# A change to a kernel

A Trainium2 kernel in raw Bass. Each change is traced through the code before it is run; then its result is given, and at the end why.

## The inputs

The reference program's inputs, by name, type and shape:

~~~text
x: float32 [6250, 256]
src: int32 [206250]
dst: int32 [206250]
L0_gnn_W: float32 [256, 256]
L0_gnn_b: float32 [256]
L0_gnn_mag_w: float32 [1, 256]
L0_gnn_mag_b: float32 [1]
L0_gnn_attn_w: float32 [1, 512]
L0_mix_Wq: float32 [4, 256, 256]
L0_mix_Wk: float32 [4, 256, 256]
L0_mix_Wv: float32 [4, 256, 256]
L0_mix_Wo: float32 [4, 256, 256]
L0_mix_bo: float32 [4, 256]
L0_mix_ln1_g: float32 [4, 256]
L0_mix_ln1_b: float32 [4, 256]
L0_mix_W1: float32 [4, 256, 1024]
L0_mix_b1: float32 [4, 1024]
L0_mix_W2: float32 [4, 1024, 256]
L0_mix_b2: float32 [4, 256]
L0_mix_ln2_g: float32 [4, 256]
L0_mix_ln2_b: float32 [4, 256]
L0_ffn_W_ih: float32 [1024, 256]
L0_ffn_W_hh: float32 [1024, 256]
L0_ffn_b_ih: float32 [1024]
L0_ffn_b_hh: float32 [1024]
L0_ffn_W_lin: float32 [2, 256]
L0_ffn_b_lin: float32 [2]
L0_ffn_fw_att: float32 [1, 256]
L0_ffn_bw_att: float32 [1, 256]
~~~

## The kernel

This version passes the check below. Parts that the changes do not touch are left out, as marked.

~~~python
from contextlib import ExitStack
import concourse.bass as bass
from concourse import mybir
from concourse.alu_op_type import AluOpType as ALU
ACT = mybir.ActivationFunctionType
AX = mybir.AxisListType
F32 = mybir.dt.float32
I32 = mybir.dt.int32
BF16 = mybir.dt.bfloat16
ds = bass.ds
N = 6250
D = 256
R = 125
NT = N // R
KC = D // 128
SR = 2 * R
# ... lines 17 to 20 left out
NSTEP = NS - 1
UB, UC = 6, 11
HW = D + 2
EW = D + 3
DEPTH, HEADS, DH, FF = 4, 8, 32, 1024
# ... lines 26 to 33 stand in the diff
def steps(eng, step):
    step(0, 0, (0, 0, 0), first=True)
    with eng.Fori(0, NSTEP // NSLOT - 1) as i:
        for j in range(1, NSLOT + 1):
            s = i * NSLOT + j
# ... lines 39 to 44 left out
    first = layer * (NSTEP * (UB + UC)) + nth * n + (2 * U0 + which * NSTEP * UB)
    per = NSTEP // NSLOT
    upto = layer * (per * (UB + UC)) + (rnd + 1) * n + (which * per * UB + (U0 if slot >= 2 else 0))
    return slot, first, n, upto
def gps_kernel(nc, x, src, dst, gnn_w, gnn_b, mag_b, attn_w, wq, wk, wv, wo, bo, g1, b1n, w1, b1, w2, b2,
# ... lines 50 to 56 stand in the diff
    def bcast(ap, n):
        return ap.partition_broadcast(n)
    top = ExitStack()
    with top:
        def sem(name):
            return top.enter_context(nc.semaphore(name))
        def sb(ctx, name, shape, dt=F32):
            return ctx.enter_context(nc.sbuf_tensor(name, shape, dt))
        def ps(ctx, name, shape=(128, 512)):
            return ctx.enter_context(nc.psum_tensor(name, list(shape), F32))
        idn = sb(top, "idn", [128, 128])
# ... lines 68 to 75 left out
        s_load = sem("s_load")
        s_dve, s_act, s_pool = sem("s_dve"), sem("s_act"), sem("s_pool")
        s_eps = sem("s_eps")
        n_z, n_pt, n_zt = sem("n_z"), sem("n_pt"), sem("n_zt")
        s_var, s_sd = sem("s_var"), sem("s_sd")
        def row_stats(dve, rows, i):
            dve.bn_stats(bst[:, 0, :], rows).then_inc(s_dve, 1)
# ... lines 83 to 87 left out
            dve.tensor_copy(mv[:, ds(i, 1), :], agg[:, 0:1, :]).then_inc(s_dve, 1)
# ... lines 89 to 94 left out
        def rstd_dve(dve):
            dve.nop().then_inc(s_var, 1)
            dve.wait_ge(s_sd, 1)
            dve.sem_inc(s_sd, -1)
# ... lines 99 to 112 stand in the diff
            y = sb(mid, "y", [R, NT, D])
            with ExitStack() as ctx:
                wg = sb(ctx, "wg", [128, KC, D + 1])
                gb = sb(ctx, "gb", [R, D])
# ... lines 117 to 119 left out
                zt = sb(ctx, "zt_g", [128, 2, KC, R])
# ... lines 121 to 125 left out
                pt = [ps(ctx, f"pt_g{b}") for b in range(2)]
                ph = [ps(ctx, f"ph_g{b}") for b in range(2)]
                g_ph, g_h, g_hf = (sem(f"g_{n}") for n in ("ph", "h", "hf"))
                g_ss, g_sig, g_row, g_st = sem("g_ss"), sem("g_sig"), sem("g_row"), [sem("g_st0"), sem("g_st1")]
                block = ctx.enter_context(nc.Block())
                @block.sync
                def _(sp):
                    loads = [(y[:], x.rearrange("(i p) c -> p i c", p=R)), (idn[:], ident), (nid[:], node_id),
                             (wg[:], gnn_w.rearrange("(k p) n -> p k n", p=128)), (gb[:], bcast(gnn_b, R)),
                             (asb[:, 0, :], bcast(attn_w[0, 0:D], R)), (asb[:, 1, :], bcast(attn_w[0, D:2 * D], R)),
                             (magb[:], bcast(mag_b, R))]
                    for to, frm in loads:
                        sp.dma_start(to, frm).then_inc(s_load, 16)
                    sp.wait_ge(s_load, 16 * len(loads))
                    sp.sem_inc(s_load, -(16 * len(loads)))
                    sp.nop().then_inc(g_hf, 1)
                    with sp.Fori(0, NT // 2) as i:
                        for b in range(2):
                            sp.wait_ge(g_row, 1)
                            sp.sem_inc(g_row, -1)
                            sp.dma_start(node_tab[ds(i * SR + b * R, R), :], hrow[:, b, :]).then_inc(g_st[b], 16)
                @block.tensor
                def _(pe):
                    with pe.Fori(0, NT // 2) as i:
                        for b in range(2):
                            pe.wait_ge(n_z, 1)
                            pe.sem_inc(n_z, -1)
                            for k in range(KC):
                                t = pe.transpose(pt[b][:, k * R:(k + 1) * R], z[:, b, k * 128:(k + 1) * 128], idn[0:R, 0:R])
# ... lines 155 to 157 left out
                            for k in range(KC):
                                m = pe.matmul(ph[b][0:R, 0:D + 1], zt[:, b, k, :], wg[:, k, :], start=(k == 0), stop=(k == KC - 1))
                            m.then_inc(g_ph, 1)
                @block.scalar
                def _(act):
# ... lines 163 to 165 left out
                    with act.Fori(0, NT // 2) as i:
                        for b in range(2):
                            act.wait_ge(n_pt, 1)
                            act.sem_inc(n_pt, -1)
                            act.activation(zt[:, b].rearrange("p k r -> p (k r)"), pt[b][:, 0:KC * R], ACT.Copy).then_inc(n_zt, 1)
                            act.wait_ge(g_h, 1)
                            act.sem_inc(g_h, -1)
                            act.activation(junk[:], tile_of(x1, i * 2 + b), ACT.Square, accum_out=ss[:, ds(i * 2 + b, 1)])
                            act.activation(mg[:, ds(i * 2 + b, 1)], ph[b][0:R, D:D + 1], ACT.Identity, bias=magb[:]).then_inc(g_hf, 1)
# ... lines 175 to 180 left out
                def _(dve):
# ... lines 182 to 184 left out
                    with dve.Fori(0, NT) as i:
                        row_stats(dve, tile_of(y, i), i)
                    rstd_dve(dve)
                    dve.nop().then_inc(g_hf, 1)
                    with dve.Fori(0, NT // 2) as i:
                        for b in range(2):
                            t = i * 2 + b
                            dve.tensor_scalar(z[:, b, :], tile_of(y, t), mv[:, ds(t, 1), 0], rs[:, ds(t, 1)],
# ... lines 193 to 229 left out
            with ExitStack() as ctx:
# ... lines 231 to 244 left out
                def edge_gather(pool, place):
                    s, c0, n, _ = place
# ... lines 247 to 254 left out
                def edge_max(dve, place):
                    s, c0, n, upto = place
# ... lines 257 to 283 left out
                def edge_sum(dve, place):
                    s, c0, n, _ = place
# ... lines 286 to 301 left out
                def edge_store(sp, place):
                    s, c0, n, _ = place
# ... lines 304 to 335 left out
                kn, kt_, za, zt = (sb(ctx, n, [128, KC]) for n in ("kn", "kt", "za", "zt_m"))
# ... lines 337 to 408 left out
                def _(sp):
# ... lines 410 to 417 left out
                    with sp.Fori(0, DEPTH) as layer:
                        def one(ap):
                            return ap[ds(layer, 1)].rearrange("a b -> (a b)")
                        loads = [(wab[:, i], w[ds(layer, 1)].rearrange("a (k p) n -> p (a k) n", p=128)) for i, w in enumerate((wq, wk, wv, wo))]
# ... lines 422 to 642 left out
                def _(dve):
# ... lines 644 to 724 left out
                    def pass_b(s, b, unit, first=False, last=False):
# ... lines 726 to 734 left out
                        def q_norm():
# ... lines 736 to 738 left out
                            dve.tensor_reduce(qsum[:], v, AX.X, ALU.add).then_inc(s_dve, 1)
# ... lines 740 to 744 left out
                            dve.tensor_tensor(flat(qn[:]).rearrange("p (h d) -> p h d", d=DH), v,
                                              qrc[:].unsqueeze(2).broadcast_to([R, 2 * HEADS, DH]), ALU.mult).then_inc(m_qn, 1)
# ... lines 747 to 770 left out
                    with dve.Fori(0, NT) as i:
                        row_stats(dve, tile_of(y, i), i)
                    dve.nop().then_inc(m_zf, 1)
                    dve.nop().then_inc(m_res, 1)
                    with dve.Fori(0, DEPTH) as layer:
                        current.append(layer)
# ... lines 777 to 779 left out
                        dve.reciprocal(zt[:], za[:]).then_inc(s_dve, 1)
                        dve.wait_ge(s_dve, 1)
                        dve.sem_inc(s_dve, -1)
                        for k in range(KC):
                            a = dve.scalar_tensor_tensor(cx[:, k, :], cx[:, k, :], zt[:, k:k + 1], blk[:], ALU.mult, ALU.mult)
# ... lines 785 to 796 left out
            with ExitStack() as ctx:
                lastb, lposb, mtb = (sb(ctx, n, [R, R]) for n in ("lastb", "lposb", "mtb"))
                tails = sb(ctx, "tails", [R, D + 1])
# ... lines 800 to 810 left out
                us = sb(ctx, "us", [R, D + 1])
                ss = sb(ctx, "ss_t", [R, NT])
                un, th, f1, f2 = (sb(ctx, n, [R, NT]) for n in ("un", "th_t", "f1", "f2"))
                junk = sb(ctx, "junk_t", [R, D])
# ... lines 815 to 842 stand in the diff
                    sp.wait_ge(t_in, 16 * len(loads))
                    sp.sem_inc(t_in, -(16 * len(loads)))
                    sp.nop().then_inc(t_go, 1)
                    with sp.Fori(0, NT // 2) as i:
                        for b in range(2):
                            sp.wait_ge(t_hrf[b], 1)
                            sp.sem_inc(t_hrf[b], -1)
                            sp.dma_start(hr[:, b, :], node_tab[ds(i * SR + b * R, R), :]).then_inc(t_hr[b], 16)
                    with sp.Fori(0, NT // 2) as i:
                        for b in range(2):
                            sp.wait_ge(t_xf[b], 1)
                            sp.sem_inc(t_xf[b], -1)
                            sp.dma_start(xt[:, b, :], x[ds(i * SR + b * R, R), :]).then_inc(t_x[b], 16)
                    with sp.Fori(0, NT // 2) as i:
# ... lines 857 to 863 stand in the diff
                    pool.sem_inc(t_pst, -1)
                    with pool.Fori(0, NT // 2) as i:
                        for b in range(2):
                            pool.wait_ge(t_rowf[b], 1)
                            pool.sem_inc(t_rowf[b], -1)
                            pool.tensor_copy(tidx[:, b:b + 1], psti[:, ds(i * 2 + b, 1)]).then_inc(s_pool, 1)
# ... lines 870 to 875 left out
                    with pool.Fori(0, NT // 2) as i:
                        for b in range(2):
                            pool.wait_ge(t_erf[b], 1)
                            pool.sem_inc(t_erf[b], -1)
                            pool.tensor_copy(tidx[:, b:b + 1], endi[:, ds(i * 2 + b, 1)]).then_inc(s_pool, 1)
# ... lines 881 to 885 left out
                def _(pe):
                    with pe.Fori(0, NT):
                        pe.wait_ge(t_w, 1)
                        pe.sem_inc(t_w, -1)
                        pe.transpose(p_w[0:R, 0:R], wgt[:], idn[0:R, 0:R]).then_inc(t_pw, 1)
                        pe.wait_ge(t_wt, 1)
                        pe.sem_inc(t_wt, -1)
                        pe.matmul(p_s[0:R, 0:D + 1], wt[:], tails[:], start=True, stop=True).then_inc(t_ps, 1)
                    with pe.Fori(0, NT // 2):
                        for b in range(2):
                            pe.wait_ge(n_z, 1)
                            pe.sem_inc(n_z, -1)
                            for k in range(KC):
                                t = pe.transpose(p_t[b][:, k * R:(k + 1) * R], z[:, b, k * 128:(k + 1) * 128], idn[0:R, 0:R])
# ... lines 900 to 908 stand in the diff
                def _(act):
                    with act.Fori(0, NT // 2) as i:
                        for b in range(2):
                            act.wait_ge(t_mm, 1)
# ... lines 913 to 921 left out
                            act.activation(junk[:], tile_of(x1, i * 2 + b), ACT.Square, accum_out=ss[:, ds(i * 2 + b, 1)]).then_inc(t_sq, 1)
# ... lines 923 to 928 left out
                    act.activation(th[:], f2[:], ACT.Tanh).then_inc(t_un, 1)
                    rstd_act(act)
                    with act.Fori(0, NT // 2):
                        for b in range(2):
                            act.wait_ge(n_pt, 1)
                            act.sem_inc(n_pt, -1)
                            act.activation(zt[:, b].rearrange("p k r -> p (k r)"), p_t[b][:, 0:KC * R], ACT.Copy).then_inc(n_zt, 1)
                @block.vector
                def _(dve):
                    dve.wait_ge(t_go, 1)
                    dve.sem_inc(t_go, -1)
                    dve.tensor_tensor(cmp[:], lastb[:].unsqueeze(1).broadcast_to([R, NT, R]), nid[:].unsqueeze(2).broadcast_to([R, NT, R]),
# ... lines 941 to 943 left out
                    dve.tensor_reduce(pst[:], cmp[:], AX.X, ALU.add).then_inc(s_dve, 1)
# ... lines 945 to 950 left out
                    for b in range(2):
                        dve.nop().then_inc(t_rowf[b], 1)
                    with dve.Fori(0, NT // 2) as i:
                        for b in range(2):
                            dve.wait_ge(t_row[b], (i + 1) * 16)
                            dve.tensor_scalar(rjunk[:, b, :], row[:, b, :], nid[:, ds(i * 2 + b, 1)], 0.0, ALU.is_le, ALU.add,
                                              accum_out=endp[:, ds(i * 2 + b, 1)]).then_inc(t_rowf[b], 1)
# ... lines 958 to 960 left out
                    dve.scalar_tensor_tensor(endp[:], pst[:], float(EC), endp[:], ALU.mult, ALU.add).then_inc(s_dve, 1)
# ... lines 962 to 967 left out
                    for b in range(2):
                        dve.nop().then_inc(t_erf[b], 1)
                        dve.nop().then_inc(t_hrf[b], 1)
                    def weights(t, b, got):
                        dve.tensor_scalar(msk[:, b, :], lastb[:], nid[:, ds(t, 1)], None, ALU.is_equal).then_inc(s_dve, 1)
                        dve.wait_ge(s_dve, 1)
                        dve.sem_inc(s_dve, -1)
                        dve.scalar_tensor_tensor(msk[:, b, :], lposb[:], endp[:, ds(t, 1)], msk[:, b, :], ALU.is_lt, ALU.mult).then_inc(s_dve, 1)
                        dve.wait_ge(s_dve, 1)
                        dve.sem_inc(s_dve, -1)
                        dve.tensor_scalar(msk[:, b, :], msk[:, b, :], 1.0, BIG, ALU.subtract, ALU.mult).then_inc(s_dve, 1)
                        dve.wait_ge(s_dve, 1)
                        dve.sem_inc(s_dve, -1)
                        dve.tensor_tensor(mm[:, b, :], mtb[:], msk[:, b, :], ALU.add).then_inc(s_dve, 1)
# ... lines 982 to 1001 left out
                    def merge(t, b):
# ... lines 1003 to 1007 left out
                        dve.tensor_scalar(c[:, b, 7:8], us[:, D:D + 1], c[:, b, 6:7], 1e-10, ALU.mult, ALU.add).then_inc(s_dve, 1)
# ... lines 1009 to 1013 left out
                        dve.tensor_tensor(c[:, b, 4:5], er[:, b, D + 2:D + 3], nid[:, ds(t, 1)], ALU.is_equal).then_inc(s_dve, 1)
                        dve.wait_ge(s_dve, 1)
                        dve.sem_inc(s_dve, -1)
                        dve.tensor_tensor(c[:, b, 7:8], c[:, b, 7:8], c[:, b, 4:5], ALU.mult).then_inc(s_dve, 1)
                        dve.wait_ge(s_dve, 1)
                        dve.sem_inc(s_dve, -1)
                        dve.tensor_tensor(c[:, b, 7:8], c[:, b, 7:8], c[:, b, 6:7], ALU.mult).then_inc(s_dve, 1)
                        dve.wait_ge(s_dve, 1)
                        dve.sem_inc(s_dve, -1)
                        dve.scalar_tensor_tensor(tile_of(x1, t), us[:, 0:D], c[:, b, 7:8], hr[:, b, 0:D], ALU.mult, ALU.add).then_inc(t_u, 1)
                        dve.wait_ge(t_sq, 1)
                        dve.sem_inc(t_sq, -1)
                        dve.nop().then_inc(t_erf[b], 1)
                        dve.nop().then_inc(t_hrf[b], 1)
                    weights(0, 0, 16)
                    with dve.Fori(0, NT // 2 - 1) as i:
# ... lines 1030 to 1041 left out
                    dve.nop().then_inc(t_th, 1)
# ... lines 1043 to 1047 left out
                    dve.tensor_tensor(f1[:], f1[:], th[:], ALU.mult).then_inc(s_dve, 1)
                    dve.wait_ge(s_dve, 1)
                    dve.sem_inc(s_dve, -1)
                    dve.tensor_tensor(un[:], un[:], f1[:], ALU.mult).then_inc(s_dve, 1)
                    dve.wait_ge(s_dve, 1)
                    dve.sem_inc(s_dve, -1)
                    dve.tensor_scalar(f2[:], un[:], 1e-8, None, ALU.add).then_inc(s_dve, 1)
# ... lines 1055 to 1059 left out
                    dve.tensor_scalar(f2[:], f2[:], 0.95, 1.0, ALU.mult, ALU.subtract).then_inc(s_dve, 1)
# ... lines 1061 to 1065 left out
                    dve.tensor_tensor(f2[:], f2[:], un[:], ALU.mult).then_inc(s_dve, 1)
                    dve.wait_ge(s_dve, 1)
                    dve.sem_inc(s_dve, -1)
                    dve.scalar_tensor_tensor(f1[:], f2[:], 1.0, f1[:], ALU.add, ALU.mult).then_inc(s_dve, 1)
                    dve.wait_ge(s_dve, 1)
                    dve.sem_inc(s_dve, -1)
                    for b in range(2):
                        dve.nop().then_inc(t_xf[b], 1)
                    with dve.Fori(0, NT // 2) as i:
                        for b in range(2):
                            t = i * 2 + b
                            dve.scalar_tensor_tensor(tile_of(x1, t), tile_of(x1, t), f1[:, ds(t, 1)], tile_of(y, t), ALU.mult, ALU.add).then_inc(s_dve, 1)
                            dve.wait_ge(s_dve, 1)
                            dve.sem_inc(s_dve, -1)
                            dve.wait_ge(t_x[b], 16)
                            dve.sem_inc(t_x[b], -16)
                            dve.tensor_tensor(tile_of(x1, t), tile_of(x1, t), xt[:, b, :], ALU.add).then_inc(s_dve, 1)
                            dve.wait_ge(s_dve, 1)
                            dve.sem_inc(s_dve, -1)
# ... lines 1085 to 1095 stand in the diff
                        dve.tensor_scalar(z[:, b, :], tile_of(x1, t), mv[:, ds(t, 1), 0], rs[:, ds(t, 1)],
                                          ALU.subtract, ALU.mult).then_inc(n_z, 1)
                    def projected(b):
                        dve.wait_ge(t_st[b], 16)
                        dve.sem_inc(t_st[b], -16)
# ... lines 1101 to 1107 stand in the diff
                        normed(i * 2 + 1, 1)
                        projected(0)
                        normed(i * 2 + 2, 0)
                        projected(1)
                    normed(NT - 1, 1)
                    projected(0)
                    projected(1)
                    for b in range(2):
# ... lines 1116 to 1225 stand in the diff
                    dve.memset(cell[:, :, :, 1:4:2], 1.0).then_inc(s_dve, 1)
                    dve.wait_ge(s_dve, 1)
# ... lines 1228 to 1294 stand in the diff
            fb = sb(ctx, "fb", [128, 2, KC])
            gl, l0, ones = (sb(ctx, n, [128, 250]) for n in ("gl", "l0", "ones"))
            wv_ = sb(ctx, "wv_", [128, KC, 250])
            tl = sb(ctx, "tl", [128, KC])
            ot = sb(ctx, "ot", [R, 2, D])
            p_l = [ps(ctx, f"p_l{b}") for b in range(2)]
            p_r = [ps(ctx, f"p_r{b}") for b in range(2)]
            o_in, o_go, o_pe, o_l, o_l0, o_f, o_t, o_pt, o_out, o_lf = (sem(f"o_{n}") for n in ("in", "go", "pe", "l", "l0", "f", "t", "pt", "out", "lf"))
            o_st = [sem("o_st0"), sem("o_st1")]
            block = ctx.enter_context(nc.Block())
            TS_ = 250
            NB = N // TS_
            @block.sync
            def _(sp):
                with nc.allow_non_contiguous_dma(reason="small parameters"):
                    loads = [(wl[:, :, l], wlin[l].rearrange("(k p) -> p k", p=128)) for l in range(2)] + [(bl[:], bcast(blin, 128))]
                    loads += [(fb[:, 0, :], fwa[0].rearrange("(k p) -> p k", p=128)), (fb[:, 1, :], bwa[0].rearrange("(k p) -> p k", p=128))]
                    for to, frm in loads:
                        sp.dma_start(to, frm).then_inc(o_in, 16)
                sp.wait_ge(o_in, 16 * len(loads))
                sp.sem_inc(o_in, -(16 * len(loads)))
                sp.nop().then_inc(o_go, 1)
                with sp.Fori(0, NT // 2) as i:
                    for b in range(2):
                        sp.wait_ge(o_out, 1)
                        sp.sem_inc(o_out, -1)
                        sp.dma_start(out[ds(i * SR + b * R, R), :], ot[:, b, :]).then_inc(o_st[b], 16)
# ... lines 1322 to 1324 left out
            def _(pe):
                pe.wait_ge(o_pe, 1)
                pe.sem_inc(o_pe, -1)
                with pe.Fori(0, NB) as i:
                    pe.wait_ge(o_lf, 1)
                    pe.sem_inc(o_lf, -1)
                    for l in range(2):
                        for k in range(KC):
                            m = pe.matmul(p_l[l][:, 0:TS_], wl[:, k, l:l + 1].broadcast_to([128, 128]), hist[:, k, ds(i * TS_, TS_)],
                                          start=(k == 0), stop=(k == KC - 1))
                    m.then_inc(o_l, 1)
                with pe.Fori(0, NT // 2):
                    for b in range(2):
                        pe.wait_ge(o_t, 1)
                        pe.sem_inc(o_t, -1)
                        for k in range(KC):
                            t = pe.transpose(p_r[b][0:R, k * 128:(k + 1) * 128], wv_[:, k, b * R:(b + 1) * R], idn[:])
                        t.then_inc(o_pt, 1)
            @block.scalar
            def _(act):
                with act.Fori(0, NB):
# ... lines 1346 to 1349 left out
            def _(dve):
# ... lines 1351 to 1355 left out
                dve.tensor_scalar(wl[:], wl[:], 0.5, None, ALU.mult).then_inc(s_dve, 1)
# ... lines 1357 to 1361 left out
                dve.nop().then_inc(o_pe, 1)
                dve.nop().then_inc(o_lf, 1)
                with dve.Fori(0, NB) as i:
                    cols = ds(i * TS_, TS_)
                    dve.wait_ge(o_l0, 1)
                    dve.sem_inc(o_l0, -1)
                    dve.scalar_tensor_tensor(gl[:, 0:TS_], p_l[1][:, 0:TS_], bl[:, 1:2], l0[:, 0:TS_], ALU.add, ALU.is_gt).then_inc(s_dve, 1)
                    dve.wait_ge(s_dve, 1)
                    dve.sem_inc(s_dve, -1)
                    dve.nop().then_inc(o_lf, 1)
                    for k in range(KC):
                        h = hist[:, k, cols]
# ... lines 1374 to 1393 left out
                with dve.Fori(0, NT // 2) as i:
                    cols = ds(i * TS_, TS_)
# ... lines 1396 to 1448 left out
~~~

## The check

Each version is built for the chip and then run in the instruction-level simulator with its race detector on. The run must end, and the outputs must be finite and agree with the reference within bounds. A version can fail by a data race, a semaphore race, a deadlock, NaN or inf, wrong values, a read of memory that it has not written, or a refusal by the build. The simulator fills memory that was never written with NaN and refuses most reads of bytes that still belong to an earlier tile.

## Change 1, to the kernel above

~~~diff
--- before.py
+++ after.py
@@ -26,8 +26,10 @@
 U0 = (EC - DEPTH * NSTEP * (UB + UC)) // 2
 assert 0 < U0 <= UC and 2 * U0 + DEPTH * NSTEP * (UB + UC) == EC and NSTEP % NSLOT == 0
 FC = FF // 128
-U = 25
+HB = (2, 3)
+TS = sum(HB)
 G4 = 4 * D
+GT = G4 // 128
 BIG = 1e30
 QK_SCALE = float(DH) ** -0.25
 EPS = 1e-5
@@ -50,7 +52,7 @@
                g2, b2n, wih, whh, bih, bhh, wlin, blin, fwa, bwa, ident, diag, node_id, tail_pos, out):
     node_tab = nc.dram_tensor("node_tab", (N, HW), F32).ap()
     edge_tab = nc.dram_tensor("edge_tab", (E, EW), F32).ap()
-    xp_tab = nc.dram_tensor("xp_tab", (N, G4), F32).ap()
+    xp_tab = nc.dram_tensor("xp_tab", (NT, 128, R * GT), F32).ap()
     edge_pj = edge_tab.rearrange("(p j) c -> p j c", j=EC)
     dst_pj = dst.rearrange("(p j) -> p j", j=EC)
     src_pj = src.rearrange("(p j) -> p j", j=EC)
@@ -99,14 +101,6 @@
             dve.reciprocal(rs[:], sd[:]).then_inc(s_dve, 1)
             dve.wait_ge(s_dve, 1)
             dve.sem_inc(s_dve, -1)
-        def scale_gates(dve, rows, f):
-            for r in rows:
-                v = r.rearrange("p (q c) -> p q c", q=4)
-                for c0, c1 in ((0, 64), (96, 160), (192, 256)):
-                    a = dve.tensor_scalar(v[:, :, c0:c1], v[:, :, c0:c1], f, None, ALU.mult)
-                a.then_inc(s_dve, 1)
-                dve.wait_ge(s_dve, 1)
-                dve.sem_inc(s_dve, -1)
         def tile_of(buf, i, n=1):
             return buf[:, ds(i, n), :].rearrange("p a c -> p (a c)")
         with ExitStack() as mid:
@@ -815,28 +809,30 @@
                 xt = sb(ctx, "xt", [R, 2, D])
                 z = sb(ctx, "z_t", [R, 2, D])
                 zt = sb(ctx, "zt_t", [128, 2, KC, R])
-                wi = sb(ctx, "wi", [128, KC, G4])
-                bi, bi2 = sb(ctx, "bi", [R, G4]), sb(ctx, "bi2", [R, G4])
-                xo = sb(ctx, "xo", [R, 2, G4])
+                wi_, wi = sb(ctx, "wi_", [128, KC, G4]), sb(ctx, "wi", [128, KC, GT, 128])
+                gb, gb2, gsc = (sb(ctx, n, [128, GT]) for n in ("gb_", "gb2", "gsc"))
+                xo = sb(ctx, "xo", [128, 2, R, GT])
                 p_w, p_s = ps(ctx, "p_w"), ps(ctx, "p_s")
+                p_x = [ps(ctx, f"p_x{b}") for b in range(4)]
                 p_t = [ps(ctx, f"p_tt{b}") for b in range(2)]
-                p_x = [ps(ctx, f"p_x{b}") for b in range(4)]
                 t_in, t_go, t_pst, t_end = sem("t_in"), sem("t_go"), sem("t_pst"), sem("t_end")
                 t_row, t_rowf = [sem("t_row0"), sem("t_row1")], [sem("t_rowf0"), sem("t_rowf1")]
                 t_er, t_erf = [sem("t_er0"), sem("t_er1")], [sem("t_erf0"), sem("t_erf1")]
                 t_hr, t_hrf = [sem("t_hr0"), sem("t_hr1")], [sem("t_hrf0"), sem("t_hrf1")]
                 t_mm, t_w, t_pw, t_wt, t_ps, t_u, t_sq = (sem(f"t_{n}") for n in ("mm", "w", "pw", "wt", "ps", "u", "sq"))
                 t_un, t_th = sem("t_un"), sem("t_th")
-                t_x, t_xf = [sem("t_x0"), sem("t_x1")], [sem("t_xf0"), sem("t_xf1")]
                 t_px, t_xo = sem("t_px"), sem("t_xo")
                 t_st = [sem("t_st0"), sem("t_st1")]
+                t_x, t_xf = [sem("t_x0"), sem("t_x1")], [sem("t_xf0"), sem("t_xf1")]
                 block = ctx.enter_context(nc.Block())
                 @block.sync
                 def _(sp):
                     ends = edge_pj[:, EC - 1, :]
                     loads = [(lastb[:], bcast(ends[:, D + 2], R)), (mtb[:], bcast(ends[:, D + 1], R)), (lposb[:], bcast(tail_pos, R)),
-                             (tails[:], ends[:, 0:D + 1]), (wi[:], wih.rearrange("(k p) n -> p k n", p=128)),
-                             (bi[:], bcast(bih, R)), (bi2[:], bcast(bhh, R))]
+                             (tails[:], ends[:, 0:D + 1]), (wi_[:], wih.rearrange("(k p) n -> p k n", p=128))]
+                    for q in range(4):
+                        for g, v in ((gb, bih), (gb2, bhh)):
+                            loads.append((g[32 * q:32 * q + 32, :], v[q * D:(q + 1) * D].rearrange("(c r) -> r c", c=GT)))
                     with nc.allow_non_contiguous_dma(reason="one float per partition's last edge"):
                         for to, frm in loads:
                             sp.dma_start(to, frm).then_inc(t_in, 16)
@@ -857,7 +853,8 @@
                         for b in range(2):
                             sp.wait_ge(t_xo, 1)
                             sp.sem_inc(t_xo, -1)
-                            sp.dma_start(xp_tab[ds(i * SR + b * R, R), :], xo[:, b, :]).then_inc(t_st[b], 16)
+                            sp.dma_start(xp_tab[ds(i * 2 + b, 1)].rearrange("a p n -> (a p) n"),
+                                         xo[:, b].rearrange("p t c -> p (t c)")).then_inc(t_st[b], 16)
                 @block.gpsimd
                 def _(pool):
                     pool.wait_ge(t_pst, 1)
@@ -900,9 +897,9 @@
                             t.then_inc(n_pt, 1)
                             pe.wait_ge(n_zt, 1)
                             pe.sem_inc(n_zt, -1)
-                            for h in range(2):
+                            for c in range(GT):
                                 for k in range(KC):
-                                    m = pe.matmul(p_x[2 * b + h][0:R, :], zt[:, b, k, :], wi[:, k, h * 512:(h + 1) * 512],
+                                    m = pe.matmul(p_x[2 * b + c // 4][:, (c % 4) * R:(c % 4 + 1) * R], wi[:, k, c, :], zt[:, b, k, :],
                                                   start=(k == 0), stop=(k == KC - 1))
                             m.then_inc(t_px, 1)
                 @block.scalar
@@ -1085,11 +1082,24 @@
                             dve.nop().then_inc(t_xf[b], 1)
                             row_stats(dve, tile_of(x1, t), t)
                     rstd_dve(dve)
-                    dve.tensor_tensor(bi[:], bi[:], bi2[:], ALU.add).then_inc(s_dve, 1)
-                    dve.wait_ge(s_dve, 1)
-                    dve.sem_inc(s_dve, -1)
-                    scale_gates(dve, [bi[:]], 0.5)
-                    scale_gates(dve, [wi[:, k, :] for k in range(KC)], 0.5)
+                    dve.memset(gsc[:], 0.5).then_inc(s_dve, 1)
+                    dve.wait_ge(s_dve, 1)
+                    dve.sem_inc(s_dve, -1)
+                    dve.memset(gsc[:, 2:6:3], 1.0).then_inc(s_dve, 1)
+                    dve.wait_ge(s_dve, 1)
+                    dve.sem_inc(s_dve, -1)
+                    dve.tensor_tensor(gb[:], gb[:], gb2[:], ALU.add).then_inc(s_dve, 1)
+                    dve.wait_ge(s_dve, 1)
+                    dve.sem_inc(s_dve, -1)
+                    dve.tensor_tensor(gb[:], gb[:], gsc[:], ALU.mult).then_inc(s_dve, 1)
+                    for k in range(KC):
+                        v_ = wi_[:, k, :].rearrange("p (q c r) -> p c q r", q=4, c=GT)
+                        for n in range(GT):
+                            a = dve.tensor_scalar(wi[:, k, n, :].rearrange("p (q r) -> p q r", q=4), v_[:, n], 1.0 if n in (2, 5) else 0.5,
+                                                  None, ALU.mult)
+                    a.then_inc(s_dve, 1)
+                    dve.wait_ge(s_dve, 2)
+                    dve.sem_inc(s_dve, -2)
                     for b in range(2):
                         dve.nop().then_inc(t_st[b], 16)
                     def normed(t, b):
@@ -1101,7 +1111,9 @@
                         dve.wait_ge(t_px, 1)
                         dve.sem_inc(t_px, -1)
                         for h in range(2):
-                            a = dve.tensor_tensor(xo[:, b, h * 512:(h + 1) * 512], p_x[2 * b + h][0:R, :], bi[:, h * 512:(h + 1) * 512], ALU.add)
+                            a = dve.tensor_tensor(xo[:, b, :, 4 * h:4 * h + 4].rearrange("p t c -> p c t"),
+                                                  p_x[2 * b + h][:, 0:4 * R].rearrange("p (c t) -> p c t", c=4),
+                                                  gb[:, 4 * h:4 * h + 4].unsqueeze(2).broadcast_to([128, 4, R]), ALU.add)
                         a.then_inc(t_xo, 1)
                     normed(0, 0)
                     with dve.Fori(0, NT // 2 - 1) as i:
@@ -1116,110 +1128,134 @@
                         dve.wait_ge(t_st[b], 16)
                         dve.sem_inc(t_st[b], -16)
         with ExitStack() as ctx:
-            hist_ = sb(ctx, "hist", [128, KC, U + N])
-            hist = hist_[:, :, U:]
+            hist_ = sb(ctx, "hist", [128, KC, HB[1] + N])
+            hist = hist_[:, :, HB[1]:]
             with ExitStack() as sub:
                 wh = sb(sub, "wh", [128, KC, G4])
-                xb = sb(sub, "xb", [128, 2, D])
-                pick = sb(sub, "pick", [128, U, 128])
-                ring = sb(sub, "ring", [128, 2 * U, KC])
-                gs = sb(sub, "gs", [128, 2, D])
-                cell = sb(sub, "cell", [128, 2, KC, 6])
+                xq = [sb(sub, f"xq{h}", [128, HB[h], GT]) for h in range(2)]
+                ring = sb(sub, "ring", [128, TS, KC])
+                cell = sb(sub, "cell", [128, TS, KC, 6])
                 og, tc = sb(sub, "og", [128, 2, KC]), sb(sub, "tc", [128, 2, KC])
                 cj = sb(sub, "cj", [128, KC, 4])
-                NA = 3 * 32
-                parts = ((0, NA), (NA, 2 * NA), (2 * NA, D))
-                p_g = [[ps(sub, f"p_g{b}{n}") for n in range(3)] for b in range(2)]
+                part_of = ((0, 3), (3, 6), (6, 8))
+                p_g = [[ps(sub, f"p_g{h}{n}") for n in range(3)] for h in range(2)]
+                p_f = ps(sub, "p_f")
                 l_in, l_z, l_go, l_pe = sem("l_in"), sem("l_z"), sem("l_go"), sem("l_pe")
                 l_x, l_xf = [sem("l_x0"), sem("l_x1")], [sem("l_xf0"), sem("l_xf1")]
-                l_g, l_t = [sem(f"l_g{n}") for n in range(3)], [sem(f"l_t{n}") for n in range(3)]
+                l_g = [sem(f"l_g{n}") for n in range(3)]
                 l_o = sem("l_o")
-                l_s, l_c, l_tc, l_h = ([sem(f"l_{n}{k}") for k in range(KC)] for n in ("s", "c", "tc", "h"))
+                l_s, l_c, l_h = ([sem(f"l_{n}{k}") for k in range(KC)] for n in ("s", "c", "h"))
+                l_tc = sem("l_tc")
                 l_hist, l_half = sem("l_hist"), sem("l_half")
                 block = sub.enter_context(nc.Block())
-                IT = N // (2 * U)
+                IT = N // TS
+                PER = R // TS
+                def place(s):
+                    return (0, s) if s < HB[0] else (1, s - HB[0])
+                def gate_at(h, u, n):
+                    c0, c1 = part_of[n]
+                    return p_g[h][n][:, u * (c1 - c0):(u + 1) * (c1 - c0)]
                 @block.sync
                 def _(sp):
+                    def rows(h, tile, it):
+                        c0 = h * HB[0] * GT
+                        return xp_tab[ds(tile, 1), :, ds(it * (TS * GT) + c0, HB[h] * GT)].rearrange("a p n -> (a p) n")
+                    def feed(h, tile, it):
+                        sp.wait_ge(l_xf[h], 1)
+                        sp.sem_inc(l_xf[h], -1)
+                        sp.dma_start(xq[h][:].rearrange("p t c -> p (t c)"), rows(h, tile, it)).then_inc(l_x[h], 16)
                     sp.dma_start(wh[:], whh.rearrange("k p n -> p k n")).then_inc(l_in, 16)
                     sp.wait_ge(l_in, 16)
                     sp.sem_inc(l_in, -16)
                     sp.nop().then_inc(l_go, 1)
-                    sp.wait_ge(l_z, 1)
-                    sp.sem_inc(l_z, -1)
-                    with sp.Fori(0, IT) as i:
-                        for h in range(2):
-                            sp.wait_ge(l_xf[h], 1)
-                            sp.sem_inc(l_xf[h], -1)
-                            for q in range(4):
-                                sp.dma_start(xb[q * U:(q + 1) * U, h, :], xp_tab[ds(i * 2 * U + h * U, U), q * D:(q + 1) * D]).then_inc(l_x[h], 16)
+                    for h in range(2):
+                        sp.nop().then_inc(l_xf[h], 1)
+                    with sp.Fori(0, NT) as tile:
+                        with sp.Fori(0, PER) as it:
+                            for h in range(2):
+                                feed(h, tile, it)
+                    feed(0, NT - 1, 0)
+                    for h in range(2):
+                        sp.wait_ge(l_xf[h], 1)
+                        sp.sem_inc(l_xf[h], -1)
                 @block.tensor
                 def _(pe):
-                    def project(s):
-                        h, u = divmod(s % (2 * U), U)
-                        b = s % 2
-                        for (c0, c1), p_ in zip(parts, p_g[b]):
-                            m = pe.matmul(p_[:, 0:c1 - c0], pick[:, u, :],
-                                          xb[:, h, c0:c1], start=True, stop=False, skip_group_check=True)
-                        return m
+                    def place_x(h, n):
+                        c0, c1 = part_of[n]
+                        return pe.matmul(p_g[h][n][:, 0:HB[h] * (c1 - c0)].rearrange("p (t c) -> p t c", c=c1 - c0), idn[:], xq[h][:, :, c0:c1],
+                                         start=True, stop=False, skip_group_check=True)
+                    def fill(cols):
+                        return pe.matmul(p_f[:, 0:cols], idn[:], wh[:, 0, 0:cols], start=True, stop=True, skip_group_check=True)
                     pe.wait_ge(l_pe, 1)
                     pe.sem_inc(l_pe, -1)
+                    pe.wait_ge(l_x[0], 16)
+                    pe.sem_inc(l_x[0], -16)
+                    for n in range(3):
+                        m = place_x(0, n)
+                    m.then_inc(l_xf[0], 1)
                     with pe.Fori(0, IT):
-                        for s in range(2 * U):
-                            h, u = divmod(s, U)
-                            b = s % 2
-                            if u == 0:
-                                pe.wait_ge(l_x[h], 64)
-                            m = project(s)
-                            if u == U - 1:
-                                m.then_inc(l_xf[h], 1)
-                            def part(n, k):
-                                c0, c1 = parts[n]
+                        for s in range(TS):
+                            h, u = place(s)
+                            def gate(c, k):
+                                n = min(c // 3, 2)
+                                to = gate_at(h, u, n)[:, c - 3 * n:c - 3 * n + 1]
                                 for q in range(4):
-                                    m = pe.matmul(p_g[b][n][32 * q:32 * q + 32, 0:c1 - c0],
-                                                  ring[:, (s - 1) % (2 * U), k:k + 1].broadcast_to([128, 32]),
-                                                  wh[:, k, D * q + c0:D * q + c1], start=False, stop=(k == KC - 1), skip_group_check=True)
+                                    m = pe.matmul(to[32 * q:32 * q + 32],
+                                                  wh[:, k, D * q + 32 * c:D * q + 32 * c + 32],
+                                                  ring[:, (s - 1) % TS, k:k + 1], start=False, stop=(k == KC - 1), skip_group_check=True)
                                 return m
                             pe.wait_ge(l_h[0], s + 1)
-                            part(0, 0)
-                            part(1, 0)
+                            for c in (0, 1, 2, 3):
+                                gate(c, 0)
                             pe.wait_ge(l_h[1], s + 1)
-                            part(0, 1).then_inc(l_g[0], 1)
-                            part(1, 1).then_inc(l_g[1], 1)
-                            part(2, 0)
-                            part(2, 1).then_inc(l_g[2], 1)
-                            pe.matmul(p_g[1 - b][-1][:, 0:128], idn[:], wh[:, 0, 0:128], start=True, stop=True, skip_group_check=True)
+                            for c in (0, 1, 2):
+                                m = gate(c, 1)
+                            m.then_inc(l_g[0], 1)
+                            for c in (4, 5):
+                                gate(c, 0)
+                            for c in (3, 4, 5):
+                                m = gate(c, 1)
+                            m.then_inc(l_g[1], 1)
+                            for k in range(KC):
+                                for c in (6, 7):
+                                    m = gate(c, k)
+                            m.then_inc(l_g[2], 1)
+                            if u == 0:
+                                pe.wait_ge(l_x[1 - h], 16)
+                                pe.sem_inc(l_x[1 - h], -16)
+                                place_x(1 - h, 0)
+                                place_x(1 - h, 1).then_inc(l_hist, 1)
+                            elif u == 1:
+                                place_x(1 - h, 2).then_inc(l_xf[1 - h], 1)
+                                fill(128)
+                            else:
+                                fill(256)
                         for k in range(KC):
-                            pe.sem_inc(l_h[k], -2 * U)
-                        for h in range(2):
-                            pe.sem_inc(l_x[h], -64)
+                            pe.sem_inc(l_h[k], -TS)
                 @block.scalar
                 def _(act):
                     with act.Fori(0, IT):
-                        for s in range(2 * U):
-                            b = s % 2
+                        for s in range(TS):
+                            h, u = place(s)
                             def gates(k):
-                                act.activation(cell[:, b, k, 0:6:2], gs[:, b, k * NA:(k + 1) * NA].rearrange("p (g r) -> p g r", g=3)[:, :, 0],
-                                               ACT.Tanh).then_inc(l_s[k], 1)
+                                act.activation(cell[:, s, k, 0:6:2], gate_at(h, u, k), ACT.Tanh).then_inc(l_s[k], 1)
                             def tanh_c(k):
-                                act.activation(tc[:, b, k:k + 1], cell[:, 1 - b, k, 5:6], ACT.Tanh).then_inc(l_tc[k], 1)
-                            act.wait_ge(l_t[0], s + 1)
+                                return act.activation(tc[:, (s % 2), k:k + 1], cell[:, (s + 1) % TS, k, 5:6], ACT.Tanh)
+                            act.wait_ge(l_g[0], s + 1)
                             gates(0)
-                            act.wait_ge(l_t[1], s + 1)
+                            act.wait_ge(l_g[1], s + 1)
                             gates(1)
                             act.wait_ge(l_c[0], s + 1)
-                            act.activation(tc[:, b, 0:1], cell[:, 1 - b, 0, 5:6], ACT.Tanh)
-                            act.wait_ge(l_t[2], s + 1)
-                            act.activation(og[:, b, :], gs[:, b, 2 * NA:D:32], ACT.Tanh).then_inc(l_o, 1)
+                            tanh_c(0)
+                            act.wait_ge(l_g[2], s + 1)
+                            act.activation(og[:, (s % 2), :], gate_at(h, u, 2), ACT.Tanh).then_inc(l_o, 1)
                             act.wait_ge(l_c[1], s + 1)
-                            tanh_c(1)
-                        for q in (l_t[0], l_t[1], l_t[2], l_c[0], l_c[1]):
-                            act.sem_inc(q, -2 * U)
+                            tanh_c(1).then_inc(l_tc, 1)
+                        for q in (l_g[0], l_g[1], l_g[2], l_c[0], l_c[1]):
+                            act.sem_inc(q, -TS)
                 @block.vector
                 def _(dve):
-                    dve.memset(xb[:], 0.0).then_inc(l_z, 1)
                     dve.memset(ring[:], 0.0)
-                    for q in range(4):
-                        dve.tensor_copy(pick[:, :, 32 * q:32 * q + 32], idn[:, U * q:U * q + U].unsqueeze(2).broadcast_to([128, U, 32]))
                     dve.memset(cell[:], 0.0).then_inc(s_dve, 1)
                     dve.wait_ge(s_dve, 1)
                     dve.sem_inc(s_dve, -1)
@@ -1228,67 +1264,58 @@
                     dve.sem_inc(s_dve, -1)
                     dve.wait_ge(l_go, 1)
                     dve.sem_inc(l_go, -1)
-                    scale_gates(dve, [wh[:, k, :] for k in range(KC)], 0.5)
-                    dve.tensor_scalar(wh[:], wh[:], 0.5, None, ALU.mult).then_inc(s_dve, 1)
+                    for k in range(KC):
+                        w_ = wh[:, k, :].rearrange("p (q c r) -> p c q r", q=4, c=GT)
+                        for c in range(GT):
+                            a = dve.tensor_scalar(w_[:, c], w_[:, c], 0.5 if c in (2, 5) else 0.25, None, ALU.mult)
+                    a.then_inc(s_dve, 1)
                     dve.wait_ge(s_dve, 1)
                     dve.sem_inc(s_dve, -1)
                     dve.nop().then_inc(l_pe, 1)
                     for k in range(KC):
                         dve.nop().then_inc(l_h[k], 1)
                     dve.nop().then_inc(l_half, 1)
-                    for h in range(2):
-                        dve.nop().then_inc(l_xf[h], 1)
                     with dve.Fori(0, IT):
-                        for s in range(2 * U):
-                            b = s % 2
-                            def turn(n):
-                                c0, c1 = parts[n]
-                                dve.transpose(gs[:, b, c0:c1], p_g[b][n][:, 0:c1 - c0]).then_inc(l_t[n], 1)
+                        for s in range(TS):
+                            h, u = place(s)
                             def new_c(k):
                                 dve.tensor_tensor_reduce(cj[:, k, :].rearrange("p (a b) -> p a b", a=2),
-                                                         cell[:, b, k, 0:4].rearrange("p (a b) -> p a b", a=2),
-                                                         cell[:, b, k, 4:6].unsqueeze(2).broadcast_to([128, 2, 2]),
-                                                         0.5, 0.0, ALU.mult, ALU.add, cell[:, 1 - b, k, 5:6]).then_inc(l_c[k], 1)
+                                                         cell[:, s, k, 0:4].rearrange("p (a b) -> p a b", a=2),
+                                                         cell[:, s, k, 4:6].unsqueeze(2).broadcast_to([128, 2, 2]),
+                                                         0.5, 0.0, ALU.mult, ALU.add, cell[:, (s + 1) % TS, k, 5:6]).then_inc(l_c[k], 1)
                             def new_h(k):
-                                dve.scalar_tensor_tensor(ring[:, s, k:k + 1], og[:, b, k:k + 1], 1.0, tc[:, b, k:k + 1],
+                                dve.scalar_tensor_tensor(ring[:, s, k:k + 1], og[:, (s % 2), k:k + 1], 1.0, tc[:, (s % 2), k:k + 1],
                                                          ALU.add, ALU.mult).then_inc(l_h[k], 1)
-                            dve.wait_ge(l_g[0], s + 1)
-                            if s % U == 0:
-                                dve.nop().then_inc(l_hist, 1)
-                            turn(0)
-                            dve.wait_ge(l_g[1], s + 1)
-                            turn(1)
                             dve.wait_ge(l_s[0], s + 1)
                             new_c(0)
-                            dve.wait_ge(l_g[2], s + 1)
-                            turn(2)
                             dve.wait_ge(l_s[1], s + 1)
                             new_c(1)
-                            if s % U == 0:
+                            if u == 0:
                                 dve.wait_ge(l_half, 1)
                                 dve.sem_inc(l_half, -1)
                             dve.wait_ge(l_o, s + 1)
                             new_h(0)
-                            dve.wait_ge(l_tc[1], s + 1)
+                            dve.wait_ge(l_tc, s + 1)
                             new_h(1)
-                        for q in l_g + l_s + [l_o, l_tc[1]]:
-                            dve.sem_inc(q, -2 * U)
+                        for q in l_s + [l_o, l_tc]:
+                            dve.sem_inc(q, -TS)
                     dve.drain().then_inc(s_dve, 1)
                     dve.wait_ge(s_dve, 1)
                     dve.sem_inc(s_dve, -1)
                     dve.nop().then_inc(l_hist, 1)
-                    dve.wait_ge(l_half, 1)
-                    dve.sem_inc(l_half, -1)
+                    dve.wait_ge(l_half, 2)
+                    dve.sem_inc(l_half, -2)
                 @block.gpsimd
                 def _(pool):
                     def keep(h, to):
+                        r0 = HB[0] * h
                         pool.wait_ge(l_hist, 1)
                         pool.sem_inc(l_hist, -1)
-                        pool.tensor_copy(hist_[:, :, ds(to, U)], ring[:, h * U:(h + 1) * U, :].rearrange("p t k -> p k t")).then_inc(l_half, 1)
+                        pool.tensor_copy(hist_[:, :, ds(to, HB[h])], ring[:, r0:r0 + HB[h], :].rearrange("p t k -> p k t")).then_inc(l_half, 1)
                     with pool.Fori(0, IT) as i:
-                        keep(1, i * 2 * U)
-                        keep(0, i * 2 * U + U)
-                    keep(1, IT * 2 * U)
+                        keep(1, i * TS)
+                        keep(0, i * TS + HB[1])
+                    keep(1, IT * TS)
             inc = sb(ctx, "inc", [128, KC, N])
             wl = sb(ctx, "wl", [128, KC, 2])
             bl = sb(ctx, "bl", [128, 2])
~~~

### Trace

1. Hunks in order.
 - Constants: `U` goes; `HB = (2, 3)`, `TS` = 5 and `GT` = 8 come.
 - `xp_tab` becomes (50, 128, 1000).
 - `scale_gates` is removed.
 - Tail tensors: `wi_`, `wi`, `gb`, `gb2`, `gsc`, `xo`. Four `p_x` and two `p_t` are reordered.
 - Loads grow to 5 + 8 = 13.
 - The xp store, the PE projection (weights now stationary), the DVE scaling and `projected` change.
 - LSTM block: `xq`, `ring` of 5, `cell` of 5, banks `p_g` 2x3 plus `p_f`; feeds, PE, ACT, DVE and pool bodies are rewritten. `l_t`, `pick`, `xb` and `gs` go; `l_tc` becomes single.

2. Space. In the tail, the old `wi`+`bi`+`bi2`+`xo` took 8192+4096+4096+8192 = 24576 bytes per partition. The new tensors take 8192+8192+8000+96 = 24480. The LSTM block loses `pick` (12800) and shrinks. PSUM: the tail has 2+4+2 = 8 banks, the LSTM 7. Both fit.

3. Bias loads. `gb[32 * q:32 * q + 32, :]` takes `v[q*D:(q+1)*D]` as `(c r) -> r c`: 32 partitions by 8. Four q cover 128 partitions, so `gb[32q+r, c] = bih[256q+32c+r]`. They sit in `loads`, under the non-contiguous allowance, and are waited on through `16 * len(loads)`. DVE has waited on `t_go` before touching them.

4. Scaling. The old code scaled columns 0:64, 96:160 and 192:256 of each q, that is chunks 0,1,3,4,6,7. The new code leaves 2 and 5 at 1.0, and `gsc[:, 2:6:3]` names exactly 2 and 5. `wh` gets 0.25, or 0.5 for 2 and 5; the old product was the same.
 Is `s_dve` sound? The multiply of `gb` adds 1 and the last `wi` write adds 1; `wait_ge(s_dve, 2)` needs both. The Skill's PSUM page calls the VectorE queue strict FIFO, so the last increment stands for the earlier writes. The wait precedes `normed(0, 0)`, whose `n_z` admits PE.

5. Projection. `wi[:, k, c, :]` is [128,128], `zt[:, b, k, :]` is [128,125], and the output is 125 columns at (c%4)*125, ending at 500 of 512. Does `start` on c=1 hurt c=0 in the same bank? Both k of c=0 are finished, and the PSUM page says `first_mm` clears bits, not data. No group is open across another.
 DVE reads `p_x[2b+h][:, 0:500]` as (c t), adds `gb` broadcast along t, and writes `xo[p, b, t, 4h+c]`. One input is PSUM and one SBUF, which is legal. PE rewrites these banks only after the next `n_z` of that b, issued behind `projected(b)`; b=0 and b=1 use different banks. The store writes 1000 contiguous elements to tile i*2+b, and the last two `t_st` waits drain it.

6. Feeds. IT = 1250 and PER = 25. Row slices at it*40: h=0 takes 16 elements, h=1 takes 24 from +16; the last ends at 24*40+40 = 1000, in bounds.
 Counts: `l_x[0]` is taken once before the PE loop and at each s=2, so 1251; SP feeds 1250 plus `feed(0, NT - 1, 0)`. `l_x[1]` is 1250 on both sides. `l_xf[0]` gets 1 + 1 + 1250 and loses 1251 + 1; `l_xf[1]` gets 1251 and loses 1251. Nothing starves. Each feed follows PE's consumption, so one DMA at a time owns each `l_x[h]`. `place_x(1 - h, 2)`, which raises `l_xf`, is the last reader of `xq`.

7. Gate arithmetic. `place_x` puts `xq[p, t, c0:c1]` at columns t*(c1-c0); `gate_at(h, u, n)` reads that. `gate(c, k)` writes column c-3n of partitions 32q..32q+31 with stationary `wh[:, k, 256q+32c : +32]` and moving `ring[:, (s-1)%5, k]`. So partition 32q+r gets gate 256q+32c+r, the layout the old transpose produced.
 Bits: `place_x` with `start=True` sets its columns on all four quadrants, and no other `start=True` hits that bank until the half is over, since the fill goes to `p_f`. Every gate matmul adds. c=7 gives n = min(2,2) and column 1, correct.

8. PSUM collisions. After `l_g[0]` PE writes banks 1 and 2 while ACT reads bank 0; after `l_g[1]` PE writes bank 2 only, then the other half's banks. Could PE at s+1 hit bank 0 or 1 during a read? It first waits `l_h[0] >= s+2`; `new_h(0)` waits `l_o`, which ACT raises after gates(0), gates(1) and the `og` read. At s=0, `place_x(1, ...)` overwrites banks read at s=4, again behind `l_h[1]`. These are ordered.

9. Odd TS: s=4 and s=0 both use `og`/`tc` slot 0. Does ACT overwrite it under DVE? ACT's s=0 writes follow `l_g[0]`, which follows PE's `l_h[1]`, raised by s=4's `new_h(1)`, the last reader. `cell[(s+1)%5, k, 5]` wraps 4 to 0 as the next step expects; odd slots 1 and 3 hold 1.0 in all five. The carry across steps runs through `l_c`, ACT, `l_h`, PE and `l_s`, so DVE's own re-read is ordered.

10. Step counters. `l_h` starts at 1; PE waits 1..5, then subtracts 5. Step 4's increment makes it 0 then 1, or 6 then 1. `l_g`, `l_s`, `l_c`, `l_o` and `l_tc` gain 5 a trip, and their waiter subtracts 5 in its own program order after waiting for 5. `tc` of k=0 has no semaphore: it precedes `og` on ACT's FIFO, and `l_o` covers it.

11. History. `l_hist` is now raised by PE. At s=0 PE has waited `l_h >= 1`, so ring 2..4 of the previous trip (or the zeros) are written; `keep(1, 5i)` copies them to columns 5i..5i+2. At s=2 PE has waited 3, so ring 0..1 are ready; `keep(0, 5i+3)` follows. The last copy ends at 6253, the width of `hist_`.
 Overwrites: DVE's wait number j on `l_half` needs the initial 1 plus keeps 0..j-1. At s=2 of trip 0, keep 0 (ring 2..4) is done before ring 2 is written; at the next s=0, keep 1 (ring 0..1) is done. At the end 1 + 2500 + 1 - 2500 = 2, which `wait_ge(l_half, 2)` takes.

12. Does `l_hist` from two engines race? DVE's final increment follows the loop; its s=4 depends on PE's s=4, behind PE's last `place_x(0, 1)` at s=2. PE's increment therefore always precedes DVE's, and a pool wait for 1 cannot be met by the wrong one first. The pool's accumulated count of 2 is harmless.

13. Removed pieces: `l_z` loses both its wait and its increment; the `l_t` waits went with the transposes. The printed text keeps no use of `U`, `parts` or `scale_gates`; left-out lines cannot be checked.

14. Weighing. No fault was found. The riskiest access is the pool's read of `ring` under the new PE trigger, closed by `pe.wait_ge(l_h[1], s + 1)` before and `dve.wait_ge(l_half, 1)` after. Residual doubt lies in the one-column matmuls and in how strictly the two-engine `l_hist` is judged. A pass is expected.

Verdict before the run: it passes the check (chance of passing: 84 in 100).

### Result

The version passed the check. It also gave the right result on a Trainium2 chip.

## Why change 1 passed

A near version failed with a data race:

~~~text
PsumBankConflict: PSUM bank conflict (core 0): Activation READ(p_g0) and the earlier PE WRITE(p_g0) both use PSUM bank 0, partitions 0-31, and nothing orders them: the earlier instruction is PE instruction #8458 and engine Activation is only synchronized with PE instructions through #8445.
Prior Instruction I-6464 :  PE Matmult out=[dt.float32@p_g0_set+4:[[512, 32], [1, 1]]] in=[dt.float32@ring_set+9:[[10, 128], [1, 1]], dt.float32@wh_set+1152:[[2048, 128], [1, 32]]] start_tensor_calc=False stop_tensor_calc=True tile_size=(128, 32) tile_position=(0, 0) 
[cut]
~~~

From that version to this one:

~~~diff
--- before.py
+++ after.py
@@ -1138,5 +1138,6 @@
                 og, tc = sb(sub, "og", [128, 2, KC]), sb(sub, "tc", [128, 2, KC])
                 cj = sb(sub, "cj", [128, KC, 4])
-                p_g = [ps(sub, f"p_g{h}") for h in range(2)]
+                part_of = ((0, 3), (3, 6), (6, 8))
+                p_g = [[ps(sub, f"p_g{h}{n}") for n in range(3)] for h in range(2)]
                 p_f = ps(sub, "p_f")
                 l_in, l_z, l_go, l_pe = sem("l_in"), sem("l_z"), sem("l_go"), sem("l_pe")
@@ -1152,4 +1153,7 @@
                 def place(s):
                     return (0, s) if s < HB[0] else (1, s - HB[0])
+                def gate_at(h, u, n):
+                    c0, c1 = part_of[n]
+                    return p_g[h][n][:, u * (c1 - c0):(u + 1) * (c1 - c0)]
                 @block.sync
                 def _(sp):
@@ -1177,20 +1181,25 @@
                 @block.tensor
                 def _(pe):
-                    def place_x(h):
-                        return pe.matmul(p_g[h][:, 0:HB[h] * GT], idn[:], xq[h][:].rearrange("p t c -> p (t c)"),
+                    def place_x(h, n):
+                        c0, c1 = part_of[n]
+                        return pe.matmul(p_g[h][n][:, 0:HB[h] * (c1 - c0)].rearrange("p (t c) -> p t c", c=c1 - c0), idn[:], xq[h][:, :, c0:c1],
                                          start=True, stop=False, skip_group_check=True)
-                    def fill():
-                        return pe.matmul(p_f[:, 0:256], idn[:], wh[:, 0, 0:256], start=True, stop=True, skip_group_check=True)
+                    def fill(cols):
+                        return pe.matmul(p_f[:, 0:cols], idn[:], wh[:, 0, 0:cols], start=True, stop=True, skip_group_check=True)
                     pe.wait_ge(l_pe, 1)
                     pe.sem_inc(l_pe, -1)
                     pe.wait_ge(l_x[0], 16)
                     pe.sem_inc(l_x[0], -16)
-                    place_x(0).then_inc(l_xf[0], 1)
+                    for n in range(3):
+                        m = place_x(0, n)
+                    m.then_inc(l_xf[0], 1)
                     with pe.Fori(0, IT):
                         for s in range(TS):
                             h, u = place(s)
                             def gate(c, k):
+                                n = min(c // 3, 2)
+                                to = gate_at(h, u, n)[:, c - 3 * n:c - 3 * n + 1]
                                 for q in range(4):
-                                    m = pe.matmul(p_g[h][32 * q:32 * q + 32, u * GT + c:u * GT + c + 1],
+                                    m = pe.matmul(to[32 * q:32 * q + 32],
                                                   wh[:, k, D * q + 32 * c:D * q + 32 * c + 32],
                                                   ring[:, (s - 1) % TS, k:k + 1], start=False, stop=(k == KC - 1), skip_group_check=True)
@@ -1212,11 +1221,14 @@
                                     m = gate(c, k)
                             m.then_inc(l_g[2], 1)
-                            if u == 1:
+                            if u == 0:
                                 pe.wait_ge(l_x[1 - h], 16)
                                 pe.sem_inc(l_x[1 - h], -16)
-                                place_x(1 - h).then_inc(l_xf[1 - h], 1)
-                            m = fill()
-                            if u == 0:
-                                m.then_inc(l_hist, 1)
+                                place_x(1 - h, 0)
+                                place_x(1 - h, 1).then_inc(l_hist, 1)
+                            elif u == 1:
+                                place_x(1 - h, 2).then_inc(l_xf[1 - h], 1)
+                                fill(128)
+                            else:
+                                fill(256)
                         for k in range(KC):
                             pe.sem_inc(l_h[k], -TS)
@@ -1227,5 +1239,5 @@
                             h, u = place(s)
                             def gates(k):
-                                act.activation(cell[:, s, k, 0:6:2], p_g[h][:, u * GT + 3 * k:u * GT + 3 * k + 3], ACT.Tanh).then_inc(l_s[k], 1)
+                                act.activation(cell[:, s, k, 0:6:2], gate_at(h, u, k), ACT.Tanh).then_inc(l_s[k], 1)
                             def tanh_c(k):
                                 return act.activation(tc[:, (s % 2), k:k + 1], cell[:, (s + 1) % TS, k, 5:6], ACT.Tanh)
@@ -1237,5 +1249,5 @@
                             tanh_c(0)
                             act.wait_ge(l_g[2], s + 1)
-                            act.activation(og[:, (s % 2), :], p_g[h][:, u * GT + 6:u * GT + 8], ACT.Tanh).then_inc(l_o, 1)
+                            act.activation(og[:, (s % 2), :], gate_at(h, u, 2), ACT.Tanh).then_inc(l_o, 1)
                             act.wait_ge(l_c[1], s + 1)
                             tanh_c(1).then_inc(l_tc, 1)
~~~

When ACT starts on the first or the second finished part of the gates, PE may still be accumulating the rest, so that is where it could break. The rule, from the PSUM skill page and matched by the message: two engines may not touch one bank × 32-partition quadrant unordered, even at disjoint columns.

The near version kept all eight chunks of a half in one bank, `p_g[h]`. Its named PE write decodes to s = 0: `ring_set+9` is slot 4, k = 1; `wh_set+1152` is k = 1, chunk 4, q = 0. After the matmul that raises `l_g[0]`, PE issues eight for chunks 4 and 5 (k = 0), four for chunk 3 (k = 1), then this one: the thirteenth, and 8458 − 8445 = 13. So ACT was synchronised only through `l_g[0]`, and its read is very likely `gates(0)`.

Here `p_g = [[ps(sub, f"p_g{h}{n}") for n in range(3)] for h in range(2)]` gives each semaphore's chunks a bank, and `gate_at` sends both engines there. After `l_g[0]` PE writes only the other banks. It returns to bank 0 of that half behind `pe.wait_ge(l_h[0], s + 1)`, which `new_h(0)` raises only after `l_o`, issued behind the reads by ACT. The split `place_x` gives each bank its own `start=True`.

The trace in hindsight. The forecast was right. Step 8 decided it: it asked for the bank PE writes while ACT reads, after each of `l_g[0]` and `l_g[1]`, and closed reuse through `l_h` and `l_o`. Recounts agree: `l_xf[0]` 1252 gained and lost, `l_xf[1]` 1251, `l_x[0]` 1251, the last history copy ending at 6253, `l_half` ending at 2. Step 13 leaves open any use of removed names in left-out lines. The pass settles that, the one-column matmuls and the `l_hist` increments from two engines for the check; the reported chip run gave the right result too.

To carry over. When a consumer starts on part of a PSUM result while TensorE still accumulates the rest, check that every separately signalled part lies in its own bank (or quadrant), and that reuse of that bank waits for the reader.
